# Attention, gated feed-forward, linear-attention blocks and a routed mixture of experts

A Trainium2 kernel in raw Bass, and a series of changes to it. Each change is traced through the code, then its result is given.

The kernel sends 4096 tokens of width 128 through an attention stage, a gated feed-forward stage, eight linear-attention blocks and a mixture of 64 experts with top-8 routing. Each stage opens a block in which every engine that it uses has its own instruction stream, and the streams are software-pipelined over chunks of 512 tokens, tiles of 128 or pairs of experts. The tensor engine writes eight PSUM banks, the scalar and vector engines read them, Pool works on SBUF, and the sync engine issues most of the plain loads. Within a block only semaphores order the engines: a producer increments a counter, mostly per chunk or tile, and a consumer waits for a count, mostly computed from the block, chunk or tile index. In stage_c a hardware loop over the blocks keeps these counters rising, with n = b * NC + c and NC = 8, and `x_ready` is carried in from stage_b already at 8.

## The kernel

This version passes the check below. Parts that the changes do not touch are left out, as marked.

~~~python
from contextlib import ExitStack
from types import SimpleNamespace
import concourse.bass as bass
from concourse import mybir
F32 = mybir.dt.float32
BF16 = mybir.dt.bfloat16
I32 = mybir.dt.int32
U32 = mybir.dt.uint32
ALU = mybir.AluOpType
ACT = mybir.ActivationFunctionType
AX = mybir.AxisListType
P = 128
D = 128
TOKENS = 8 * 512
TILE = 128
NT = TOKENS // TILE
CH = 512
NC = TOKENS // CH
TPC = CH // TILE
HEADS, HD = 16, 8
HIDDEN, NJ = 384, 3
BLOCKS = 8
FF, NF = 512, 4
E, TOPK, CAP, FE = 64, 8, 64, 96
PAIRS = E // 2
ROW = D + 2 * E
DUMP = TOKENS * TOPK
EXP_LN_SET = "natural_log_exp_and_others"
# ... lines 29 to 35 left out
def live(k, u, lag, n, unroll=2):
    return not isinstance(k, int) or 0 <= k * unroll + u - lag < n
# ... lines 38 to 48 left out
def beyond(t, n):
    return not isinstance(t, int) or t >= n
def constants(nc, k, a):
    with ExitStack() as ctx:
        s_zero = ctx.enter_context(nc.semaphore("c_zero"))
        s_sel = ctx.enter_context(nc.semaphore("c_sel"))
        s_iota = ctx.enter_context(nc.semaphore("c_iota"))
        s_eps = ctx.enter_context(nc.semaphore("c_eps"))
        block = ctx.enter_context(nc.Block())
        @block.gpsimd
        def _(pool):
            pool.memset(k.ident[:], 0.0).then_inc(s_zero, 1)
            pool.memset(k.tri[:], 1.0).then_inc(s_zero, 1)
            pool.memset(k.ones[:], 1.0).then_inc(s_zero, 1)
            pool.wait_ge(s_zero, 3)
            pool.affine_select(out=k.ident[:], in_=k.ident[:], compare_op=ALU.not_equal, fill=1.0,
                               base=0, pattern=[[-1, P]], channel_multiplier=1).then_inc(s_sel, 1)
            pool.affine_select(out=k.tri[:], in_=k.tri[:], compare_op=ALU.is_gt, fill=0.0,
                               base=0, pattern=[[1, P]], channel_multiplier=-1).then_inc(s_sel, 1)
            pool.iota(k.iota_p[:], pattern=[[0, 1]], base=0, channel_multiplier=1).then_inc(s_iota, 1)
            pool.iota(k.iota_c[:], pattern=[[1, CAP]], base=0, channel_multiplier=0).then_inc(s_iota, 1)
        @block.vector
        def _(dve):
            dve.memset(k.eps5[:], 1e-5).then_inc(s_eps, 1)
            dve.memset(k.zeros[:], 0.0).then_inc(s_eps, 1)
            dve.memset(k.eps6[:], 1e-6).then_inc(s_eps, 1)
            dve.memset(k.mhalf[:], -0.5).then_inc(s_eps, 1)
            dve.wait_ge(s_iota, 2)
            dve.tensor_copy(k.place_of[:].rearrange("p (c q) -> p c q", q=2),
                            k.iota_c[:].unsqueeze(2).to_broadcast([P, CAP, 2])).then_inc(s_eps, 1)
            dve.wait_ge(s_sel, 2)
            dve.tensor_reduce(k.parmask[:], k.ident[:].rearrange("p (m q) -> p q m", q=2), AX.X, ALU.add).then_inc(s_eps, 1)
            dve.tensor_copy(k.iota_pf[:], k.iota_p[:]).then_inc(s_eps, 1)
def cleared_later(nc, ctx, prefix):
    made = []
    def clear():
        nc.clear_and_free_semaphores(made)
        nc.all_engine_barrier()
    ctx.callback(clear)
    def sem(name):
        made.append(nc.alloc_semaphore(name=prefix + name))
        return made[-1]
    return sem
def stage_a(nc, k, a):
    with ExitStack() as ctx:
        sb = lambda n, s, t=F32: ctx.enter_context(nc.sbuf_tensor("a_" + n, s, t))
# ... lines 95 to 119 left out
        DEPTH = 9
        L_SC, L_PVP, L_PV, L_NORM, L_OT, L_FC, L_LN, L_XN, L_BACK = 1, 2, 3, 4, 5, 6, 7, 8, 9
        NDVE = 6
        @block.sync
        def _(sp):
            sp.dma_start(wqkv[:], a.wqkv).then_inc(w_in, 16)
            sp.dma_start(wfc[:], a.wfc).then_inc(w_in, 16)
            def step(kk, u):
                if live(kk, u, 0, NT):
                    g, t, r = lagged(kk, u, 0)
                    if beyond(t, 2):
                        sp.wait_ge(qkv_done, t - 1)
                    sp.dma_start(x_in[:, r, :], a.xt[:, bass.ds(t * TILE, TILE)]).then_inc(x_here[r], 16)
                if live(kk, u, L_FC, NT):
                    g, t, r = lagged(kk, u, L_FC)
                    if beyond(t, 2):
                        sp.wait_ge(dsem, (t - 2) * 2 + 1)
                    sp.dma_start(x_res[:, r, :], a.x[bass.ds(t * TILE, TILE), :]).then_inc(r_here[r], 16)
            steps(sp, NT, DEPTH, step)
# ... lines 139 to 210 left out
        def _(dve):
            def step(kk, u):
# ... lines 213 to 254 left out
                if live(kk, u, L_LN, NT):
# ... lines 256 to 258 left out
                    if beyond(t, 2):
                        dve.wait_ge(xn_done, t - 1)
                    dve.tensor_tensor(y[:, r, :], ps[6][:, 0:D], x_res[:, r, :], ALU.add).then_inc(dsem, 1)
                    dve.wait_ge(dsem, t * 2 + 1)
                    dve.bn_stats(st[:, r, :], y[:, r, :]).then_inc(dsem, 1)
                if live(kk, u, L_XN, NT):
                    g, t, r = lagged(kk, u, L_XN)
                    dve.wait_ge(rstd_done, t + 1)
                    if beyond(t, 2):
                        dve.wait_ge(back_done, t - 1)
                    if live(kk, u, L_LN, NT):
                        dve.wait_ge(dsem, lagged(kk, u, L_LN)[1] * 2 + 2)
                    dve.tensor_scalar(xn[:, r, :], y[:, r, :], mv[:, r, 0:1], rstd[:, r, :], ALU.subtract, ALU.mult).then_inc(xn_done, 1)
                if live(kk, u, L_LN, NT):
                    g, t, r = lagged(kk, u, L_LN)
                    if not live(kk, u, L_XN, NT):
                        dve.wait_ge(dsem, t * 2 + 2)
                    dve.bn_aggr(mv[:, r, :], st[:, r, :]).then_inc(stat_done, 1)
                if live(kk, u, 0, NT):
                    g, t, r = lagged(kk, u, 0)
# ... lines 279 to 288 left out
        def _(pool):
            def step(kk, u):
                if live(kk, u, L_PVP, NT):
                    g, t, r = lagged(kk, u, L_PVP)
                    pool.wait_ge(pvp_done, t + 1)
                    if beyond(t, 2):
                        pool.wait_ge(pv_done, t - 1)
                    h = HEADS // 2
                    pool.tensor_tensor(pvh[:, r, :, :], pv[:, r, 0:h, :], pv[:, r, h:2 * h, :], ALU.add).then_inc(half_done, 1)
                if live(kk, u, L_LN, NT):
                    g, t, r = lagged(kk, u, L_LN)
                    pool.wait_ge(stat_done, t + 1)
                    if beyond(t, 2):
                        pool.wait_ge(xn_done, t - 1)
                    pool.tensor_tensor(var[:, r, :], mv[:, r, 1:2], k.eps5[:, 0:1], ALU.add).then_inc(var_done, 1)
                    pool.wait_ge(var_done, t + 1)
                    pool.tensor_tensor(rstd[:, r, :], var[:, r, :], k.mhalf[:, 0:1], ALU.pow).then_inc(rstd_done, 1)
            steps(pool, NT, DEPTH, step)
def norm_set(nc, ctx, sem, name, fwd_bank, back_bank, eps, xn=None, ring=2):
    sb = lambda n, s, t=F32: ctx.enter_context(nc.sbuf_tensor(f"{name}_{n}", s, t))
    sem = lambda n, of=sem: of(f"{name[2:]}_{n}")
    return SimpleNamespace(
        fwd=fwd_bank, back=back_bank, eps=eps, ring=ring,
        mark=sb("mark", [P, 1]), y=sb("y", [P, 2, CH]), st=sb("st", [P, TPC, 6]), mv=sb("mv", [P, TPC, 2]),
        var=sb("var", [P, TPC]), rstd=sb("rstd", [P, 2, TPC]), xn=sb("xn", [P, 2, TPC, D]) if xn is None else xn,
        y_ready=sem("y_ready"), fwd_done=sem("fwd_done"), stat_done=sem("stat_done"),
        aggr_done=sem("aggr_done"), var_done=sem("var_done"), rstd_done=sem("rstd_done"),
        xn_done=sem("xn_done"), back_done=sem("back_done"),
    )
def older(n, c, ago):
    return n - ago + 1 if c >= ago else (n - c if not isinstance(n, int) else None)
def wait_older(eng, sem, n, c, ago):
    v = older(n, c, ago)
    if v is not None:
        eng.wait_ge(sem, v)
def norm_fwd(pe, k, L, n, c):
    pe.wait_ge(L.y_ready, n + 1)
    wait_older(pe, L.xn_done, n, c, 1)
    for j in range(TPC):
        mm = pe.transpose(L.fwd[:, j * D:(j + 1) * D], L.y[:, c % 2, j * D:(j + 1) * D], k.ident[:])
    mm.then_inc(L.fwd_done, 1)
def norm_stats(dve, k, L, n, c):
    dve.wait_ge(L.fwd_done, n + 1)
    for j in range(TPC):
        st = dve.bn_stats(L.st[:, j, :], L.fwd[:, j * D:(j + 1) * D])
    st.then_inc(L.stat_done, 1)
    dve.wait_ge(L.stat_done, n + 1)
    dve.tensor_copy(L.mark[:], L.st[:, 0, 0:1])
    for j in range(TPC):
        ag = dve.bn_aggr(L.mv[:, j, :], L.st[:, j, :])
    ag.then_inc(L.aggr_done, 1)
def norm_rstd(pool, k, L, n, c):
    pool.wait_ge(L.aggr_done, n + 1)
    pool.tensor_tensor(L.var[:], L.mv[:, :, 1], L.eps[:], ALU.add).then_inc(L.var_done, 1)
    pool.wait_ge(L.var_done, n + 1)
    pool.tensor_tensor(L.rstd[:, c % 2, :], L.var[:], k.mhalf[:], ALU.pow).then_inc(L.rstd_done, 1)
def norm_apply(dve, k, L, n, c):
    dve.wait_ge(L.rstd_done, n + 1)
    wait_older(dve, L.back_done, n, c, L.ring)
    for j in range(TPC):
        ts = dve.tensor_scalar(L.xn[:, c % L.ring, j, :], L.fwd[:, j * D:(j + 1) * D], L.mv[:, j, 0:1],
                               L.rstd[:, c % 2, j:j + 1], ALU.subtract, ALU.mult)
    ts.then_inc(L.xn_done, 1)
def norm_back(pe, k, L, n, c, read, ahead=0):
    pe.wait_ge(L.xn_done, n + 1)
    if ahead:
        pe.wait_ge(read, n + ahead)
    else:
        wait_older(pe, read, n, c, 1)
    for j in range(TPC):
        mm = pe.transpose(L.back[:, j * D:(j + 1) * D], L.xn[:, c % L.ring, j, :], k.ident[:])
    mm.then_inc(L.back_done, 1)
def stage_b(nc, k, a):
    with ExitStack() as ctx:
        sb = lambda n, s, t=F32: ctx.enter_context(nc.sbuf_tensor("b_" + n, s, t))
        sem = cleared_later(nc, ctx, "b_")
        wint = sb("wint", [P, 3 * HIDDEN], I32)
        w = sb("w", [P, 3 * HIDDEN])
# ... lines 367 to 371 left out
        L = norm_set(nc, ctx, sem, "b_ln", ps[5], ps[6], k.eps5)
        out_done = k.x_ready
        block = ctx.enter_context(nc.Block())
        DEPTH = 4
        at = lambda c: slice(c * CH, (c + 1) * CH)
        @block.sync
        def _(sp):
            sp.dma_start(wint[:], a.wffn).then_inc(w_in, 16)
        @block.tensor
        def _(pe):
            pe.wait_ge(w_done, 1)
            for s in range(NC + DEPTH):
# ... lines 384 to 395 left out
                if 0 <= s - 1 < NC:
                    c = s - 1
                    if c >= 1:
                        pe.wait_ge(L.y_ready, c)
                    for j in range(NJ):
                        pe.wait_ge(h_done, NJ * c + j + 1)
# ... lines 402 to 407 left out
        def _(act):
            for s in range(NC + DEPTH):
                if s < NC:
                    for j in range(NJ):
                        m = NJ * s + j
                        act.wait_ge(gate_done, m + 1)
                        if m >= 2:
                            act.wait_ge(h_done, m - 1)
                        act.activation(sg[:, m % 2, :], ps[m % 2][:], ACT.Silu).then_inc(silu_done, 1)
                if 0 <= s - 3 < NC:
                    c = s - 3
                    act.wait_ge(L.back_done, c + 1)
                    act.activation(k.xt[:, at(c)], L.back[:], ACT.Copy).then_inc(out_done, 1)
        @block.vector
        def _(dve):
            dve.wait_ge(w_in, 16)
            dve.tensor_scalar(w[:], wint[:], 1.0 / 127.0, None, ALU.mult).then_inc(w_done, 1)
            for s in range(NC + DEPTH):
                if 0 <= s - 3 < NC:
                    norm_apply(dve, k, L, s - 3, s - 3)
                if s < NC:
                    for j in range(NJ):
                        m = NJ * s + j
                        dve.wait_ge(silu_done, m + 1)
                        dve.wait_ge(up_done, m + 1)
                        if s >= 2:
                            dve.wait_ge(down_done, s - 1)
                        dve.tensor_tensor(h[:, s % 2, j, :], sg[:, m % 2, :], ps[2 + m % 2][:], ALU.mult).then_inc(h_done, 1)
                if 0 <= s - 2 < NC:
                    norm_stats(dve, k, L, s - 2, s - 2)
                if 0 <= s - 1 < NC:
                    c = s - 1
                    dve.wait_ge(down_done, c + 1)
                    if c >= 2:
                        dve.wait_ge(L.fwd_done, c - 1)
                    dve.tensor_tensor(L.y[:, c % 2, :], ps[4][:], k.xt[:, at(c)], ALU.add).then_inc(L.y_ready, 1)
        @block.gpsimd
        def _(pool):
            for s in range(NC + DEPTH):
                if 0 <= s - 2 < NC:
                    norm_rstd(pool, k, L, s - 2, s - 2)
                if 0 <= s - 4 < NC:
                    c = s - 4
                    pool.wait_ge(out_done, c + 1)
                    pool.tensor_copy(k.xt0[:, at(c)], k.xt[:, at(c)]).then_inc(copied, 1)
def stage_c(nc, k, a):
    with ExitStack() as ctx:
        sb = lambda n, s, t=F32: ctx.enter_context(nc.sbuf_tensor("c_" + n, s, t))
# ... lines 456 to 467 left out
         lz_done, z_done, qz_done, wokv_done, wo_done, g1_done, x1_done, hp_done, hg_done, w2_done, g2_done) = map(
            sem, "w1_in w2_in b1p_done q_done k_done v_done eq_done ek_done emin_done qf_done kf_done kv_done "
                 "lz_done z_done qz_done wokv_done wo_done g1_done x1_done hp_done hg_done w2_done g2_done".split())
        ps = k.ps
        x_ready = k.x_ready
        cleared, contrib = sem("cleared"), k.contrib.rearrange("(p r) d -> p (r d)", p=P)
        L1 = norm_set(nc, ctx, sem, "c_ln1", ps[1], ps[2], k.eps6)
        L2 = norm_set(nc, ctx, sem, "c_ln2", ps[6], ps[7], k.eps6)
        block = ctx.enter_context(nc.Block())
        at = lambda c: slice(c * CH, (c + 1) * CH)
        vec = lambda i: w2[:, O_V + i:O_V + i + 1]
        BO, B1, B2, S_LN1, B_LN1, S_LN2, B_LN2 = 0, 1, 5, 6, 7, 8, 9
        DEPTH = 6
        @block.sync
        def _(sp):
            with sp.Fori(0, BLOCKS) as b:
                sp.wait_ge(kv_done, b * NC)
                sp.dma_start(w1[:], a.w1[bass.ds(b * P, P), :]).then_inc(w1_in, 16)
                sp.wait_ge(x_ready, b * NC + NC)
                sp.dma_start(w2[:], a.w2[bass.ds(b * P, P), :]).then_inc(w2_in, 16)
                for i in range(2):
                    sp.dma_start(contrib[:, bass.ds(b * 4096 + i * 2048, 2048)], k.zeros[:]).then_inc(cleared, 16)
            sp.wait_ge(cleared, BLOCKS * 32)
        @block.tensor
        def _(pe):
            with pe.Fori(0, BLOCKS) as b:
                pe.wait_ge(w1_in, b * 16 + 16)
                for c in range(NC):
                    n = b * NC + c
                    pe.wait_ge(x_ready, n + 1)
                    wait_older(pe, tq_done, n, c, 2)
                    pe.matmul(ps[c % 2][:], w1[:, 0:D], k.xt[:, at(c)], start=True, stop=True).then_inc(q_done, 1)
                    wait_older(pe, kf_done, n, c, 2)
                    pe.matmul(ps[2 + c % 2][:], w1[:, D:2 * D], k.xt[:, at(c)], start=True, stop=True).then_inc(k_done, 1)
                    wait_older(pe, kv_done, n, c, 2)
                    pe.matmul(ps[4 + c % 2][:], w1[:, 2 * D:3 * D], k.xt[:, at(c)], start=True, stop=True).then_inc(v_done, 1)
                pe.wait_ge(w2_in, b * 16 + 16)
                pe.wait_ge(kv_done, b * NC + NC)
                for s in range(NC + DEPTH):
                    c, n = s, b * NC + s
                    if c < NC:
                        pe.wait_ge(wokv_done, n + 1)
                        pe.wait_ge(qz_done, n + 1)
                        wait_older(pe, g1_done, n, c, 1)
                        pe.matmul(ps[0][:], wo_kv[:, c % 2, :], qz[:, at(c)], start=True, stop=True).then_inc(wo_done, 1)
                    c, n = s - 1, b * NC + (s - 1)
                    if 0 <= c < NC:
                        norm_fwd(pe, k, L1, n, c)
                    c, n = s - 2, b * NC + (s - 2)
                    if 0 <= c < NC:
                        norm_back(pe, k, L1, n, c, x1_done)
                    c, n = s - 3, b * NC + (s - 3)
                    if 0 <= c < NC:
                        pe.wait_ge(x1_done, n + 1)
                        for j in range(NF):
                            pe.wait_ge(hg_done, n * NF + max(j - 1, 0))
                            pe.matmul(ps[3 + j % 2][:], w2[:, O_W1 + j * P:O_W1 + (j + 1) * P], k.xt[:, at(c)],
                                      start=True, stop=True).then_inc(hp_done, 1)
                    c, n = s - 5, b * NC + (s - 5)
                    if 0 <= c < NC:
                        norm_fwd(pe, k, L2, n, c)
                    c, n = s - 4, b * NC + (s - 4)
                    if 0 <= c < NC:
                        wait_older(pe, g2_done, n, c, 1)
                        for j in range(NF):
                            pe.wait_ge(hg_done, n * NF + j + 1)
                            mm = pe.matmul(ps[5][:], w2[:, O_W2 + j * D:O_W2 + (j + 1) * D], h[:, c % 2, j, :],
                                           start=j == 0, stop=j == NF - 1)
                        mm.then_inc(w2_done, 1)
                    c, n = s - 6, b * NC + (s - 6)
                    if 0 <= c < NC:
                        norm_back(pe, k, L2, n, c, x_ready, ahead=NC)
        @block.scalar
        def _(act):
            with act.Fori(0, BLOCKS) as b:
                act.preload_act_table_set(EXP_LN_SET)
                act.wait_ge(w1_in, b * 16 + 16)
                for s in range(NC + 1):
                    c, n = s, b * NC + s
                    if c < NC:
                        act.wait_ge(q_done, n + 1)
                        wait_older(act, qf_done, n, c, 2)
                        act.activation(eq[:, c % 2, :], ps[c % 2][:], ACT.Exp, bias=w1[:, 3 * D:3 * D + 1]).then_inc(eq_done, 1)
                        if c == 0:
                            act.wait_ge(b1p_done, b + 1)
                        act.activation(tq[:, c % 2, :], ps[c % 2][:], ACT.Identity, bias=b1p[:, 0:1]).then_inc(tq_done, 1)
                        act.wait_ge(k_done, n + 1)
                        wait_older(act, kf_done, n, c, 2)
                        act.activation(ek[:, c % 2, :], ps[2 + c % 2][:], ACT.Exp, bias=w1[:, 3 * D + 1:3 * D + 2]).then_inc(ek_done, 1)
                    c, n = s - 1, b * NC + (s - 1)
                    if 0 <= c:
                        act.wait_ge(kf_done, n + 1)
                        act.activation(lz[:, c % 2, :], qf[:, c % 2, :], ACT.Ln, bias=k.eps6[:, 0:1], scale=ksum[:, c:c + 1]).then_inc(lz_done, 1)
                        act.wait_ge(lz_done, n + 1)
                        wait_older(act, qz_done, n, c, 2)
                        act.activation(z[:, c % 2, :], lz[:, c % 2, :], ACT.Exp, scale=-1.0).then_inc(z_done, 1)
                act.wait_ge(w2_in, b * 16 + 16)
                for s in range(NC + DEPTH):
                    c, n = s, b * NC + s
                    if c < NC:
                        act.wait_ge(wo_done, n + 1)
                        wait_older(act, L1.y_ready, n, c, 2)
                        act.activation(g1[:, c % 2, :], ps[0][:], ACT.Gelu_apprx_tanh, bias=vec(BO)).then_inc(g1_done, 1)
                    c, n = s - 2, b * NC + (s - 2)
                    if 0 <= c < NC:
                        act.wait_ge(L1.back_done, n + 1)
                        act.activation(k.xt[:, at(c)], L1.back[:], ACT.Identity, bias=vec(B_LN1), scale=vec(S_LN1)).then_inc(x1_done, 1)
                    c, n = s - 3, b * NC + (s - 3)
                    if 0 <= c < NC:
                        wait_older(act, w2_done, n, c, 2)
                        for j in range(NF):
                            act.wait_ge(hp_done, n * NF + j + 1)
                            act.activation(h[:, c % 2, j, :], ps[3 + j % 2][:], ACT.Gelu_apprx_tanh, bias=vec(B1 + j)).then_inc(hg_done, 1)
                    c, n = s - 4, b * NC + (s - 4)
                    if 0 <= c < NC:
                        act.wait_ge(w2_done, n + 1)
                        wait_older(act, L2.y_ready, n, c, 2)
                        act.activation(g2[:, c % 2, :], ps[5][:], ACT.Gelu_apprx_tanh, bias=vec(B2)).then_inc(g2_done, 1)
                    c, n = s - 6, b * NC + (s - 6)
                    if 0 <= c < NC:
                        act.wait_ge(L2.back_done, n + 1)
                        act.activation(k.xt[:, at(c)], L2.back[:], ACT.Identity, bias=vec(B_LN2), scale=vec(S_LN2)).then_inc(x_ready, 1)
        @block.vector
        def _(dve):
            with dve.Fori(0, BLOCKS) as b:
                dve.wait_ge(w1_in, b * 16 + 16)
                dve.tensor_scalar(b1p[:], w1[:, 3 * D:3 * D + 2], 1.0, None, ALU.add).then_inc(b1p_done, 1)
                for c in range(NC):
                    n = b * NC + c
                    dve.wait_ge(eq_done, n + 1)
                    dve.tensor_scalar(eq[:, c % 2, :], eq[:, c % 2, :], 1.0, -1.0, ALU.min, ALU.add).then_inc(emin_done, 1)
                    dve.wait_ge(ek_done, n + 1)
                    dve.tensor_scalar(ek[:, c % 2, :], ek[:, c % 2, :], 1.0, None, ALU.min).then_inc(emin_done, 1)
                    dve.wait_ge(emin_done, n * 2 + 1)
                    dve.wait_ge(tq_done, n + 1)
                    wait_older(dve, qz_done, n, c, 2)
                    dve.scalar_tensor_tensor(qf[:, c % 2, :], eq[:, c % 2, :], 1.0, tq[:, c % 2, :], ALU.add, ALU.max).then_inc(qf_done, 1)
                    dve.wait_ge(emin_done, n * 2 + 2)
                    dve.scalar_tensor_tensor(kf[:, c % 2, :], ps[2 + c % 2][:], b1p[:, 1:2], ek[:, c % 2, :], ALU.add, ALU.max,
                                             accum_out=ksum[:, c:c + 1]).then_inc(kf_done, 1)
                    dve.wait_ge(kf_done, n + 1)
                    dve.wait_ge(v_done, n + 1)
                    dve.scalar_tensor_tensor(kv[:], ps[4 + c % 2][:], w1[:, 3 * D + 2:3 * D + 3], kf[:, c % 2, :], ALU.add, ALU.mult,
                                             accum_out=kvsum[:, c:c + 1]).then_inc(kv_done, 1)
                dve.wait_ge(w2_in, b * 16 + 16)
                dve.wait_ge(kv_done, b * NC + NC)
                for s in range(NC + DEPTH):
                    c, n = s, b * NC + s
                    if c < NC:
                        wait_older(dve, wo_done, n, c, 2)
                        dve.tensor_scalar(wo_kv[:, c % 2, :], w2[:, 0:D], kvsum[:, c:c + 1], None, ALU.mult).then_inc(wokv_done, 1)
                    c, n = s - 2, b * NC + (s - 2)
                    if 0 <= c < NC:
                        norm_apply(dve, k, L1, n, c)
                    c, n = s - 1, b * NC + (s - 1)
                    if 0 <= c < NC:
                        norm_stats(dve, k, L1, n, c)
                    c, n = s - 6, b * NC + (s - 6)
                    if 0 <= c < NC:
                        norm_apply(dve, k, L2, n, c)
                    c, n = s - 5, b * NC + (s - 5)
                    if 0 <= c < NC:
                        norm_stats(dve, k, L2, n, c)
        @block.gpsimd
        def _(pool):
            with pool.Fori(0, BLOCKS) as b:
                for c in range(NC):
                    n = b * NC + c
                    pool.wait_ge(z_done, n + 1)
                    pool.tensor_tensor(qz[:, at(c)], qf[:, c % 2, :], z[:, c % 2, :], ALU.mult).then_inc(qz_done, 1)
                for s in range(NC + DEPTH):
                    c, n = s, b * NC + s
                    if c < NC:
                        pool.wait_ge(g1_done, n + 1)
                        wait_older(pool, L1.fwd_done, n, c, 2)
                        pool.tensor_tensor(L1.y[:, c % 2, :], g1[:, c % 2, :], k.xt[:, at(c)], ALU.add).then_inc(L1.y_ready, 1)
                    c, n = s - 1, b * NC + (s - 1)
                    if 0 <= c < NC:
                        norm_rstd(pool, k, L1, n, c)
                    c, n = s - 4, b * NC + (s - 4)
                    if 0 <= c < NC:
                        pool.wait_ge(g2_done, n + 1)
                        wait_older(pool, L2.fwd_done, n, c, 2)
                        pool.tensor_tensor(L2.y[:, c % 2, :], g2[:, c % 2, :], k.xt[:, at(c)], ALU.add).then_inc(L2.y_ready, 1)
                    c, n = s - 5, b * NC + (s - 5)
                    if 0 <= c < NC:
                        norm_rstd(pool, k, L2, n, c)
def stage_d_route(nc, k, a):
    with ExitStack() as ctx:
        sb = lambda n, s, t=F32: ctx.enter_context(nc.sbuf_tensor("d_" + n, s, t))
        sem = cleared_later(nc, ctx, "d_")
        FAR = 8192.0
# ... lines 660 to 675 left out
        L = norm_set(nc, ctx, sem, "d_ln", ps[5], ps[6], k.eps5, xn=row[:, :, :, 0:D], ring=4)
# ... lines 677 to 686 left out
        STEPS = NC + 6
        @block.sync
        def _(sp):
            sp.dma_start(ws[:], a.ws).then_inc(w_in, 16)
            sp.dma_start(wsd[:], a.wsd).then_inc(w_in, 16)
            for c in range(NC):
                sp.wait_ge(row_done, 2 * c + 2)
                sp.dma_start(k.rows[c * CH:(c + 1) * CH, :].rearrange("(j p) w -> p j w", p=P), row[:, c % 4, :, :])\
                    .then_inc(rows_out[c % 4], 16)
            for i in range(4):
                sp.wait_ge(rows_out[i], 16 * (NC // 4))
# ... lines 698 to 751 left out
        def _(act):
            for s in range(STEPS):
                c = s - 2
                if 0 <= c < NC:
                    act.wait_ge(lg_done, c + 1)
                    if c >= 2:
                        act.wait_ge(mask_done, c - 1)
                    act.activation(lg[:, c % 2, :, :], ps[0][:, 0:TPC * E].rearrange("p (j e) -> p j e", e=E), ACT.Copy).then_inc(lgc_done, 1)
                    act.wait_ge(gate_done, c + 1)
                    if c >= 1:
                        act.wait_ge(hs_done, c)
                    act.activation(sg[:], ps[1][0:FE, :], ACT.Silu).then_inc(silu_done, 1)
                c = s - 1
                if 0 <= c < NC:
                    act.wait_ge(L.back_done, c + 1)
                    if c >= 2:
                        act.wait_ge(up_done, c - 1)
                    act.activation(zt[:, c % 2, :], L.back[:], ACT.Copy).then_inc(zt_done, 1)
                c = s - 3
                if 0 <= c < NC:
                    act.wait_ge(sh_done, c + 1)
                    if c >= 2:
                        act.wait_ge(em_done, c - 1)
                    act.activation(ex[:, c % 2, :, :], sh[:, c % 2, :, :], ACT.Exp).then_inc(ex_done, 1)
# ... lines 776 to 859 left out
        def _(pool):
            for t in range(NT):
                pool.memset(pay[:, t, 0:1], float(t))
                pool.memset(pay[:, t, 3:4], float(t % TPC))
            pool.memset(pay[:, :, 2:3], 1.0)
            pool.tensor_copy(pay[:, :, 1], k.iota_pf[:].to_broadcast([P, NT])).then_inc(pay_done, 1)
            for s in range(STEPS):
                c = s
                if c < NC:
                    if c >= 2:
                        pool.wait_ge(L.fwd_done, c - 1)
                    pool.tensor_tensor(L.y[:, c % 2, :], k.xt0[:, at(c)], k.xt[:, at(c)], ALU.add).then_inc(L.y_ready, 1)
                    norm_rstd(pool, k, L, c, c)
def stage_d_experts(nc, k, a):
    U = 4
    with ExitStack() as ctx:
        sb = lambda n, s, t=F32: ctx.enter_context(nc.sbuf_tensor("e_" + n, s, t))
        sem = cleared_later(nc, ctx, "e_")
        sems = lambda n: [sem(f"{n}{i}") for i in range(U)]
        tab = sb("tab", [P, PAIRS, 4])
        tok, tok8, none, dest0 = (sb(n, [P, PAIRS]) for n in ("tok", "tok8", "none", "dest0"))
        token = sb("token", [P, PAIRS], I32)
        idx, dest = sb("idx", [P, U, 1], I32), sb("dest", [P, U, 1], I32)
        got = sb("got", [P, U, ROW])
        picks, pick = sb("picks", [P, U, 2, 2]), sb("pick", [P, U, 2])
        wgu, wd = sb("wgu", [P, U, 2, 2 * FE]), sb("wd", [FE, U, 2, D])
        xb = sb("xb", [P, 2, P])
        sg, h = sb("sg", [FE, 2, P]), sb("h", [FE, 2, 2, P])
        y = sb("y", [P, U, D])
        FARROW = 65536.0
# ... lines 890 to 894 left out
        DEPTH = 5
        L_GOT, L_GU, L_Y, L_SC = 2, 3, 4, 5
        @block.sync
        def _(sp):
            def step(kk, u):
                if live(kk, u, 0, PAIRS, U):
                    g, t, r = lagged(kk, u, 0, U)
                    if beyond(t, U):
                        sp.wait_ge(yp_done, t - U + 1)
                    sp.dma_start(wgu[:, r, :, :], a.wgu[bass.ds(t * P, P), :].rearrange("p (h w) -> p h w", h=2)).then_inc(w_in[r], 16)
                    sp.dma_start(wd[:, r, :, :], a.wd[bass.ds(t * FE, FE), :].rearrange("p (h w) -> p h w", h=2)).then_inc(w_in[r], 16)
            steps(sp, PAIRS, DEPTH, step, U)
        @block.gpsimd
        def _(pool):
            def step(kk, u):
                if live(kk, u, 0, PAIRS, U):
                    g, t, r = lagged(kk, u, 0, U)
                    pool.wait_ge(idx_done, t + 1)
                    if beyond(t, U):
                        pool.wait_ge(tr_done, t - U + 1)
                        pool.wait_ge(picks_done, t - U + 1)
                    pool.indirect_dma_start(got[:, r, :], None, k.rows, bass.IndirectOffsetOnAxis(ap=idx[:, r, :], axis=0)).then_inc(g_in[r], 16)
                if live(kk, u, L_SC, PAIRS, U):
                    g, t, r = lagged(kk, u, L_SC, U)
                    pool.wait_ge(dest_done, t + 1)
                    pool.wait_ge(y_done, t + 1)
                    pool.indirect_dma_start(k.contrib, bass.IndirectOffsetOnAxis(ap=dest[:, r, :], axis=0), y[:, r, :], None,
                                            bounds_check=DUMP - 1, oob_is_err=False).then_inc(s_out[r], 16)
            steps(pool, PAIRS, DEPTH, step, U, rolled=False)
            for i in range(U):
                pool.wait_ge(s_out[i], 16 * (PAIRS // U))
        @block.tensor
        def _(pe):
            def step(kk, u):
                if live(kk, u, L_GOT, PAIRS, U):
                    g, t, r = lagged(kk, u, L_GOT, U)
                    pe.wait_ge(g_in[r], g * 16 + 16)
                    if beyond(t, 1):
# ... lines 933 to 955 left out
        def _(act):
            def step(kk, u):
                if live(kk, u, L_Y, PAIRS, U):
                    g, t, r = lagged(kk, u, L_Y, U)
                    act.wait_ge(yp_done, t + 1)
                    act.wait_ge(pick_done, t + 1)
                    if beyond(t, U):
                        act.wait_ge(s_out[r], g * 16)
                    act.activation(y[:, r, :], ps[3 + r % 2][:, 0:D], ACT.Copy, scale=pick[:, r, 0:1]).then_inc(y_done, 1)
                if live(kk, u, L_GU, PAIRS, U):
                    g, t, r = lagged(kk, u, L_GU, U)
                    act.wait_ge(gu_done, t + 1)
                    if beyond(t, 2):
                        act.wait_ge(h_done, t - 1)
                    act.activation(sg[:, r % 2, :], ps[1 + r % 2][0:FE, 0:P], ACT.Silu).then_inc(silu_done, 1)
                if live(kk, u, L_GOT, PAIRS, U):
                    g, t, r = lagged(kk, u, L_GOT, U)
                    act.wait_ge(tr_done, t + 1)
                    if beyond(t, 2):
                        act.wait_ge(gu_done, t - 1)
                    act.activation(xb[:, r % 2, :], ps[0][:, 0:P], ACT.Copy).then_inc(xb_done, 1)
            steps(act, PAIRS, DEPTH, step, U)
        @block.vector
        def _(dve):
# ... lines 980 to 991 left out
            chain(dve.scalar_tensor_tensor(dest0[:], tab[:, :, 3], -float(TOPK), tok8[:], ALU.mult, ALU.add))
            def step(kk, u):
                if live(kk, u, 0, PAIRS, U):
                    g, t, r = lagged(kk, u, 0, U)
                    if beyond(t, U):
                        dve.wait_ge(g_in[r], g * 16)
                    dve.tensor_copy(idx[:, r, :], token[:, bass.ds(t, 1)]).then_inc(idx_done, 1)
                if live(kk, u, L_GOT, PAIRS, U):
                    g, t, r = lagged(kk, u, L_GOT, U)
# ... lines 1001 to 1011 left out
                    dve.wait_ge(pick_done, t + 1)
                    dve.tensor_tensor(dest[:, r, :], pick[:, r, 1:2], dest0[:, bass.ds(t, 1)], ALU.add).then_inc(dest_done, 1)
                if live(kk, u, L_GU, PAIRS, U):
                    g, t, r = lagged(kk, u, L_GU, U)
# ... lines 1016 to 1018 left out
                    for e in range(2):
                        cols = slice(e * CAP, (e + 1) * CAP)
                        i = dve.tensor_tensor(h[:, r % 2, e, e:P:2], sg[:, r % 2, cols], ps[1 + r % 2][0:FE, P + e * CAP:P + (e + 1) * CAP], ALU.mult)
                    i.then_inc(h_done, 1)
            steps(dve, PAIRS, DEPTH, step, U)
def stage_d_sum(nc, k, a):
    U = 4
    with ExitStack() as ctx:
        sb = lambda n, s, t=F32: ctx.enter_context(nc.sbuf_tensor("f_" + n, s, t))
        sem = cleared_later(nc, ctx, "f_")
        sems = lambda n: [sem(f"{n}{i}") for i in range(U)]
        st, mv, var, rstd, mark = sb("st", [P, 2, 6]), sb("mv", [P, 4, 2]), sb("var", [P, 2, 1]), sb("rstd", [P, 4, 1]), sb("mark", [P, 1])
        con = sb("con", [P, U, TOPK, D])
        tot, y, out = sb("tot", [P, 2, D]), sb("y", [P, 4, D]), sb("out", [P, U, D])
        c_in, o_out = sems("c_in"), sems("o_out")
        clean = sem("clean")
        (tot_done, y_done, st_done, mv_done, var_done, rstd_done, out_done) = map(
            sem, "tot_done y_done st_done mv_done var_done rstd_done out_done".split())
        block = ctx.enter_context(nc.Block())
        DEPTH = 4
        L_SUM, L_OUT = 2, 3
        contrib = k.contrib.rearrange("(t r) d -> t (r d)", r=TOPK)
        @block.sync
        def _(sp):
            def step(kk, u):
                if live(kk, u, 0, NT, U):
                    g, t, r = lagged(kk, u, 0, U)
                    if beyond(t, U):
                        sp.wait_ge(tot_done, t - U + 1)
                    sp.dma_start(con[:, r, :, :].rearrange("p r d -> p (r d)"), contrib[bass.ds(t * P, P), :]).then_inc(c_in[r], 16)
            steps(sp, NT, DEPTH, step, U)
        @block.scalar
        def _(act):
            def step(kk, u):
                if live(kk, u, L_OUT, NT, U):
                    g, t, r = lagged(kk, u, L_OUT, U)
                    act.wait_ge(out_done, t + 1)
                    act.dma_start(a.out[bass.ds(t * P, P), :], out[:, r, :]).then_inc(o_out[r], 16)
            steps(act, NT, DEPTH, step, U)
            for i in range(U):
                act.wait_ge(o_out[i], 16 * (NT // U))
        @block.vector
        def _(dve):
            dve.memset(mv[:], 0.0).then_inc(clean, 1)
            dve.wait_ge(clean, 1)
            def step(kk, u):
                if live(kk, u, L_OUT, NT, U):
                    g, t, r = lagged(kk, u, L_OUT, U)
                    dve.wait_ge(rstd_done, t + 1)
                    if beyond(t, U):
                        dve.wait_ge(o_out[r], g * 16)
                    dve.tensor_scalar(out[:, r, :], y[:, r, :], mv[:, r, 0:1], rstd[:, r, :], ALU.subtract, ALU.mult).then_inc(out_done, 1)
                if live(kk, u, L_SUM, NT, U):
                    g, t, r = lagged(kk, u, L_SUM, U)
                    dve.wait_ge(c_in[r], g * 16 + 16)
                    if beyond(t, 2):
                        dve.wait_ge(y_done, t - 1)
                    dve.tensor_reduce(tot[:, r % 2, :], con[:, r, :, :].rearrange("p r d -> p d r"), AX.X, ALU.add).then_inc(tot_done, 1)
                    dve.wait_ge(tot_done, t + 1)
                    if beyond(t, U):
                        dve.wait_ge(out_done, t - U + 1)
                    dve.tensor_tensor(y[:, r, :], tot[:, r % 2, :], k.base[:, bass.ds(t, 1), :].rearrange("p o d -> p (o d)"), ALU.add).then_inc(y_done, 1)
                    dve.wait_ge(y_done, t + 1)
                    if beyond(t, 2):
                        dve.wait_ge(mv_done, t - 1)
                    dve.bn_stats(st[:, r % 2, :], y[:, r, :]).then_inc(st_done, 1)
                    dve.wait_ge(st_done, t + 1)
                    dve.tensor_copy(mark[:], st[:, r % 2, 0:1])
                    dve.bn_aggr(mv[:, r, :], st[:, r % 2, :]).then_inc(mv_done, 1)
            steps(dve, NT, DEPTH, step, U)
        @block.gpsimd
        def _(pool):
            def step(kk, u):
                if live(kk, u, L_SUM, NT, U):
                    g, t, r = lagged(kk, u, L_SUM, U)
                    pool.wait_ge(mv_done, t + 1)
                    if beyond(t, 2):
                        pool.wait_ge(rstd_done, t - 1)
                    pool.tensor_tensor(var[:, r % 2, :], mv[:, r, 1:2], k.eps5[:, 0:1], ALU.add).then_inc(var_done, 1)
                    if beyond(t, U):
                        pool.wait_ge(out_done, t - U + 1)
                    pool.wait_ge(var_done, t + 1)
                    pool.tensor_tensor(rstd[:, r, :], var[:, r % 2, :], k.mhalf[:, 0:1], ALU.pow).then_inc(rstd_done, 1)
            steps(pool, NT, DEPTH, step, U)
def build(nc, a):
# ... lines 1104 to 1112 left out
def shared(nc, ctx):
    sb = lambda n, s, t=F32: ctx.enter_context(nc.sbuf_tensor(n, s, t))
    return SimpleNamespace(
        ps=[ctx.enter_context(nc.psum_tensor(f"bank{i}", [P, 512], F32)) for i in range(8)],
# ... lines 1117 to 1123 left out
        rows=nc.dram_tensor("rows", [TOKENS, ROW], F32).ap(),
        contrib=nc.dram_tensor("contrib", [DUMP, D], F32).ap(),
        x_ready=ctx.enter_context(nc.semaphore("x_ready")),
# ... lines 1127 to 1154 left out
def kernel(**inputs):
# ... lines 1156 to 1160 left out
    a = {n: nc.dram_tensor("in_" + n, v.shape, mybir.dt.from_np(v.dtype), kind="ExternalInput").ap() for n, v in arrays.items()}
    a["out"] = nc.dram_tensor("out_0", [TOKENS, D], F32, kind="ExternalOutput").ap()
# ... lines 1163 to 1166 left out
~~~

## The check

Each version is built for the chip and then run in the instruction-level simulator with its race detector on. The run must end, and the outputs must be finite and agree with the reference within bounds. A version can fail by a data race (a PSUM bank conflict among them), a semaphore race, a deadlock, NaN or inf, wrong values, a read of memory that it has not written, or a refusal by the build. The simulator fills memory that was never written with NaN and refuses most reads of bytes that still belong to an earlier tile.

## Change 1, to the kernel above

~~~diff
--- before.py
+++ after.py
@@ -349,12 +349,9 @@
         ts = dve.tensor_scalar(L.xn[:, c % L.ring, j, :], L.fwd[:, j * D:(j + 1) * D], L.mv[:, j, 0:1],
                                L.rstd[:, c % 2, j:j + 1], ALU.subtract, ALU.mult)
     ts.then_inc(L.xn_done, 1)
-def norm_back(pe, k, L, n, c, read, ahead=0):
+def norm_back(pe, k, L, n, c, read):
     pe.wait_ge(L.xn_done, n + 1)
-    if ahead:
-        pe.wait_ge(read, n + ahead)
-    else:
-        wait_older(pe, read, n, c, 1)
+    wait_older(pe, read, n, c, 1)
     for j in range(TPC):
         mm = pe.transpose(L.back[:, j * D:(j + 1) * D], L.xn[:, c % L.ring, j, :], k.ident[:])
     mm.then_inc(L.back_done, 1)
@@ -474,34 +471,36 @@
         L1 = norm_set(nc, ctx, sem, "c_ln1", ps[1], ps[2], k.eps6)
         L2 = norm_set(nc, ctx, sem, "c_ln2", ps[6], ps[7], k.eps6)
         block = ctx.enter_context(nc.Block())
+        begin = lambda eng, *sems: [eng.sem_inc(s, NC) for s in sems]
         at = lambda c: slice(c * CH, (c + 1) * CH)
         vec = lambda i: w2[:, O_V + i:O_V + i + 1]
         BO, B1, B2, S_LN1, B_LN1, S_LN2, B_LN2 = 0, 1, 5, 6, 7, 8, 9
         DEPTH = 6
         @block.sync
         def _(sp):
-            with sp.Fori(0, BLOCKS) as b:
+            with sp.Fori(1, BLOCKS + 1) as b:
                 sp.wait_ge(kv_done, b * NC)
-                sp.dma_start(w1[:], a.w1[bass.ds(b * P, P), :]).then_inc(w1_in, 16)
-                sp.wait_ge(x_ready, b * NC + NC)
-                sp.dma_start(w2[:], a.w2[bass.ds(b * P, P), :]).then_inc(w2_in, 16)
+                sp.dma_start(w1[:], a.w1[bass.ds(b * P - P, P), :]).then_inc(w1_in, 16)
+                sp.wait_ge(x_ready, b * NC)
+                sp.dma_start(w2[:], a.w2[bass.ds(b * P - P, P), :]).then_inc(w2_in, 16)
                 for i in range(2):
-                    sp.dma_start(contrib[:, bass.ds(b * 4096 + i * 2048, 2048)], k.zeros[:]).then_inc(cleared, 16)
+                    sp.dma_start(contrib[:, bass.ds((b - 1) * 4096 + i * 2048, 2048)], k.zeros[:]).then_inc(cleared, 16)
             sp.wait_ge(cleared, BLOCKS * 32)
         @block.tensor
         def _(pe):
-            with pe.Fori(0, BLOCKS) as b:
-                pe.wait_ge(w1_in, b * 16 + 16)
+            begin(pe, q_done, k_done, v_done, wo_done, w2_done, *[hp_done] * NF, L1.fwd_done, L1.back_done, L2.fwd_done, L2.back_done)
+            with pe.Fori(1, BLOCKS + 1) as b:
+                pe.wait_ge(w1_in, b * 16)
                 for c in range(NC):
                     n = b * NC + c
-                    pe.wait_ge(x_ready, n + 1)
+                    pe.wait_ge(x_ready, n - NC + 1)
                     wait_older(pe, tq_done, n, c, 2)
                     pe.matmul(ps[c % 2][:], w1[:, 0:D], k.xt[:, at(c)], start=True, stop=True).then_inc(q_done, 1)
                     wait_older(pe, kf_done, n, c, 2)
                     pe.matmul(ps[2 + c % 2][:], w1[:, D:2 * D], k.xt[:, at(c)], start=True, stop=True).then_inc(k_done, 1)
                     wait_older(pe, kv_done, n, c, 2)
                     pe.matmul(ps[4 + c % 2][:], w1[:, 2 * D:3 * D], k.xt[:, at(c)], start=True, stop=True).then_inc(v_done, 1)
-                pe.wait_ge(w2_in, b * 16 + 16)
+                pe.wait_ge(w2_in, b * 16)
                 pe.wait_ge(kv_done, b * NC + NC)
                 for s in range(NC + DEPTH):
                     c, n = s, b * NC + s
@@ -536,12 +535,13 @@
                         mm.then_inc(w2_done, 1)
                     c, n = s - 6, b * NC + (s - 6)
                     if 0 <= c < NC:
-                        norm_back(pe, k, L2, n, c, x_ready, ahead=NC)
+                        norm_back(pe, k, L2, n, c, x_ready)
         @block.scalar
         def _(act):
-            with act.Fori(0, BLOCKS) as b:
+            begin(act, eq_done, tq_done, ek_done, lz_done, z_done, g1_done, x1_done, *[hg_done] * NF, g2_done)
+            with act.Fori(1, BLOCKS + 1) as b:
                 act.preload_act_table_set(EXP_LN_SET)
-                act.wait_ge(w1_in, b * 16 + 16)
+                act.wait_ge(w1_in, b * 16)
                 for s in range(NC + 1):
                     c, n = s, b * NC + s
                     if c < NC:
@@ -561,7 +561,7 @@
                         act.wait_ge(lz_done, n + 1)
                         wait_older(act, qz_done, n, c, 2)
                         act.activation(z[:, c % 2, :], lz[:, c % 2, :], ACT.Exp, scale=-1.0).then_inc(z_done, 1)
-                act.wait_ge(w2_in, b * 16 + 16)
+                act.wait_ge(w2_in, b * 16)
                 for s in range(NC + DEPTH):
                     c, n = s, b * NC + s
                     if c < NC:
@@ -589,8 +589,11 @@
                         act.activation(k.xt[:, at(c)], L2.back[:], ACT.Identity, bias=vec(B_LN2), scale=vec(S_LN2)).then_inc(x_ready, 1)
         @block.vector
         def _(dve):
-            with dve.Fori(0, BLOCKS) as b:
-                dve.wait_ge(w1_in, b * 16 + 16)
+            begin(dve, *[emin_done] * 2, qf_done, kf_done, kv_done, wokv_done)
+            for L in (L1, L2):
+                begin(dve, L.stat_done, L.aggr_done, L.xn_done)
+            with dve.Fori(1, BLOCKS + 1) as b:
+                dve.wait_ge(w1_in, b * 16)
                 dve.tensor_scalar(b1p[:], w1[:, 3 * D:3 * D + 2], 1.0, None, ALU.add).then_inc(b1p_done, 1)
                 for c in range(NC):
                     n = b * NC + c
@@ -609,7 +612,7 @@
                     dve.wait_ge(v_done, n + 1)
                     dve.scalar_tensor_tensor(kv[:], ps[4 + c % 2][:], w1[:, 3 * D + 2:3 * D + 3], kf[:, c % 2, :], ALU.add, ALU.mult,
                                              accum_out=kvsum[:, c:c + 1]).then_inc(kv_done, 1)
-                dve.wait_ge(w2_in, b * 16 + 16)
+                dve.wait_ge(w2_in, b * 16)
                 dve.wait_ge(kv_done, b * NC + NC)
                 for s in range(NC + DEPTH):
                     c, n = s, b * NC + s
@@ -630,7 +633,8 @@
                         norm_stats(dve, k, L2, n, c)
         @block.gpsimd
         def _(pool):
-            with pool.Fori(0, BLOCKS) as b:
+            begin(pool, qz_done, *(m for L in (L1, L2) for m in (L.y_ready, L.var_done, L.rstd_done)))
+            with pool.Fori(1, BLOCKS + 1) as b:
                 for c in range(NC):
                     n = b * NC + c
                     pool.wait_ge(z_done, n + 1)
~~~

The change makes stage_c count blocks from 1, raises most of its semaphores by NC-based amounts through begin, and drops the ahead argument of norm_back. Two things are to be checked: whether norm_back for L2 waits on x_ready until the previous read of L2.back has ended, and whether the count that the scalar engine awaits on b1p_done is one that the vector engine has reached in that block.

For `L2`, `norm_back` now calls `wait_older(pe, read, n, c, 1)` with `x_ready` as `read`. `older` gives n for c >= 1 and `n - c`, which is b * 8, for c = 0. Stage_b left `x_ready` at 8 and each block adds 8. Once the scalar engine has made the read before chunk c of block b, the count is 8 + (b - 1) * 8 + c = n, so the wait names the end of that read.

`b1p_done` appears in no `begin` list, and the vector engine adds 1 to it per block. In block b = 1 it stands at 1, while the scalar engine runs `act.wait_ge(b1p_done, b + 1)` and asks for 2. The activation into `eq` precedes that wait; those into `tq` and `ek` follow it.

The vector engine passes `eq_done` at 9 and reaches `dve.wait_ge(ek_done, n + 1)`. With n = 8 it needs 9, and `ek_done` holds the 8 from `begin`. The ninth increment lies behind the scalar engine's wait. The second `b1p_done` increment lies in the vector engine's pass b = 2, behind this one. Neither engine can move.

Verdict: it deadlocks.

Result: the version deadlocked.

~~~text
DeadlockException: Deadlock detected!
simulate(): machine quiescent with 20 timeline(s) still parked — deadlock:
  Core 0: DVE waits for ACT, ACT waits for DVE.
  The program has branches, so an instruction said to be still to come may never run.
  Core 0: DVE is stuck at I-3248 (TensorScalarPtr, kernel.py:603): c_ek_done (Sem113) is 8 and must be >= 9. ACT I-2879 (Activation, kernel.py:556) would add 1, but comes 2 instructions after I-2876, where ACT is stuck; 7 more instructions would add to it.
  Core 0: ACT is stuck at I-2876 (Activation, kernel.py:553): c_b1p_done (Sem108) is 1 and must be >= 2. DVE I-3240 (TensorScalarPtr, kernel.py:597) adds 1 on each pass of its loop, and DVE is stuck in that loop at I-3248.
  Core 0: SP is stuck at I-8044 (FusedRegOps, just before kernel.py:483): c_kv_done (Sem117)
~~~

## Change 2, to the kernel above

~~~diff
--- before.py
+++ after.py
@@ -561,7 +561,7 @@
                         act.wait_ge(lz_done, n + 1)
                         wait_older(act, qz_done, n, c, 2)
                         act.activation(z[:, c % 2, :], lz[:, c % 2, :], ACT.Exp, scale=-1.0).then_inc(z_done, 1)
-                act.wait_ge(w2_in, b * 16 + 16)
+                act.wait_ge(w2_in, b * 16)
                 for s in range(NC + DEPTH):
                     c, n = s, b * NC + s
                     if c < NC:
~~~

The change lowers the count that the scalar engine awaits on w2_in in stage_c from b * 16 + 16 to b * 16. Two things are to be checked: whether the wait on wo_done orders the block's w2 load before the first activation that reads vec(BO), and whether every later read of w2 by the scalar engine ends before the next block's load overwrites it.

`w2_in` gains 16 per block, from one load. The tensor engine runs `pe.wait_ge(w2_in, b * 16 + 16)` before the loop whose first matmul raises `wo_done`; the Trainium skill, page "DMA: Bandwidth & Descriptors", states that the full 16 means all data has landed. `wo_done` gains 8 per block from that matmul alone. The scalar engine's first activation with `vec(BO)` follows `act.wait_ge(wo_done, n + 1)` with n = b * 8, a count that only block b's first matmul reaches. So the load has landed before `w2` is read, and every later scalar read in the block follows that wait.

In each chunk the scalar engine reads `w2` in eight activations. Their signals form one chain: `g1_done`, the `L1` semaphores, `x1_done`, four pairs of `hp_done` and `hg_done`, `w2_done`, `g2_done`, the `L2` semaphores, `x_ready`. The four pairs overlap, but the matmuls that raise `w2_done` await all four `hg_done` counts, and each other link is awaited by the next, so a chunk's `x_ready` increment follows all eight reads.

The load for block b + 1 waits for `x_ready` at (b + 1) * 8 + 8: the 8 from stage_b and 8 from each of blocks 0 to b. No read is outstanding when `w2` is overwritten.

Verdict: it passes the check.

Result: the version passed the check.

## Change 3, on top of change 2

~~~diff
--- before.py
+++ after.py
@@ -349,12 +349,9 @@
         ts = dve.tensor_scalar(L.xn[:, c % L.ring, j, :], L.fwd[:, j * D:(j + 1) * D], L.mv[:, j, 0:1],
                                L.rstd[:, c % 2, j:j + 1], ALU.subtract, ALU.mult)
     ts.then_inc(L.xn_done, 1)
-def norm_back(pe, k, L, n, c, read, ahead=0):
+def norm_back(pe, k, L, n, c, read):
     pe.wait_ge(L.xn_done, n + 1)
-    if ahead:
-        pe.wait_ge(read, n + ahead)
-    else:
-        wait_older(pe, read, n, c, 1)
+    wait_older(pe, read, n, c, 1)
     for j in range(TPC):
         mm = pe.transpose(L.back[:, j * D:(j + 1) * D], L.xn[:, c % L.ring, j, :], k.ident[:])
     mm.then_inc(L.back_done, 1)
@@ -474,19 +471,20 @@
         L1 = norm_set(nc, ctx, sem, "c_ln1", ps[1], ps[2], k.eps6)
         L2 = norm_set(nc, ctx, sem, "c_ln2", ps[6], ps[7], k.eps6)
         block = ctx.enter_context(nc.Block())
+        begin = lambda eng, *sems: [eng.sem_inc(s, NC) for s in sems]
         at = lambda c: slice(c * CH, (c + 1) * CH)
         vec = lambda i: w2[:, O_V + i:O_V + i + 1]
         BO, B1, B2, S_LN1, B_LN1, S_LN2, B_LN2 = 0, 1, 5, 6, 7, 8, 9
         DEPTH = 6
         @block.sync
         def _(sp):
-            with sp.Fori(0, BLOCKS) as b:
+            with sp.Fori(1, BLOCKS + 1) as b:
                 sp.wait_ge(kv_done, b * NC)
-                sp.dma_start(w1[:], a.w1[bass.ds(b * P, P), :]).then_inc(w1_in, 16)
-                sp.wait_ge(x_ready, b * NC + NC)
-                sp.dma_start(w2[:], a.w2[bass.ds(b * P, P), :]).then_inc(w2_in, 16)
+                sp.dma_start(w1[:], a.w1[bass.ds(b * P - P, P), :]).then_inc(w1_in, 16)
+                sp.wait_ge(x_ready, b * NC)
+                sp.dma_start(w2[:], a.w2[bass.ds(b * P - P, P), :]).then_inc(w2_in, 16)
                 for i in range(2):
-                    sp.dma_start(contrib[:, bass.ds(b * 4096 + i * 2048, 2048)], k.zeros[:]).then_inc(cleared, 16)
+                    sp.dma_start(contrib[:, bass.ds((b - 1) * 4096 + i * 2048, 2048)], k.zeros[:]).then_inc(cleared, 16)
             sp.wait_ge(cleared, BLOCKS * 32)
         @block.tensor
         def _(pe):
@@ -501,7 +499,7 @@
                     pe.matmul(ps[2 + c % 2][:], w1[:, D:2 * D], k.xt[:, at(c)], start=True, stop=True).then_inc(k_done, 1)
                     wait_older(pe, kv_done, n, c, 2)
                     pe.matmul(ps[4 + c % 2][:], w1[:, 2 * D:3 * D], k.xt[:, at(c)], start=True, stop=True).then_inc(v_done, 1)
-                pe.wait_ge(w2_in, b * 16 + 16)
+                pe.wait_ge(w2_in, b * 16)
                 pe.wait_ge(kv_done, b * NC + NC)
                 for s in range(NC + DEPTH):
                     c, n = s, b * NC + s
@@ -536,12 +534,13 @@
                         mm.then_inc(w2_done, 1)
                     c, n = s - 6, b * NC + (s - 6)
                     if 0 <= c < NC:
-                        norm_back(pe, k, L2, n, c, x_ready, ahead=NC)
+                        norm_back(pe, k, L2, n, c, x_ready)
         @block.scalar
         def _(act):
-            with act.Fori(0, BLOCKS) as b:
+            begin(act, eq_done, tq_done, ek_done, lz_done, z_done, g1_done, x1_done, *[hg_done] * NF, g2_done)
+            with act.Fori(1, BLOCKS + 1) as b:
                 act.preload_act_table_set(EXP_LN_SET)
-                act.wait_ge(w1_in, b * 16 + 16)
+                act.wait_ge(w1_in, b * 16)
                 for s in range(NC + 1):
                     c, n = s, b * NC + s
                     if c < NC:
@@ -549,7 +548,7 @@
                         wait_older(act, qf_done, n, c, 2)
                         act.activation(eq[:, c % 2, :], ps[c % 2][:], ACT.Exp, bias=w1[:, 3 * D:3 * D + 1]).then_inc(eq_done, 1)
                         if c == 0:
-                            act.wait_ge(b1p_done, b + 1)
+                            act.wait_ge(b1p_done, b)
                         act.activation(tq[:, c % 2, :], ps[c % 2][:], ACT.Identity, bias=b1p[:, 0:1]).then_inc(tq_done, 1)
                         act.wait_ge(k_done, n + 1)
                         wait_older(act, kf_done, n, c, 2)
@@ -589,8 +588,11 @@
                         act.activation(k.xt[:, at(c)], L2.back[:], ACT.Identity, bias=vec(B_LN2), scale=vec(S_LN2)).then_inc(x_ready, 1)
         @block.vector
         def _(dve):
-            with dve.Fori(0, BLOCKS) as b:
-                dve.wait_ge(w1_in, b * 16 + 16)
+            begin(dve, *[emin_done] * 2, qf_done, kf_done, kv_done, wokv_done)
+            for L in (L1, L2):
+                begin(dve, L.stat_done, L.aggr_done, L.xn_done)
+            with dve.Fori(1, BLOCKS + 1) as b:
+                dve.wait_ge(w1_in, b * 16)
                 dve.tensor_scalar(b1p[:], w1[:, 3 * D:3 * D + 2], 1.0, None, ALU.add).then_inc(b1p_done, 1)
                 for c in range(NC):
                     n = b * NC + c
@@ -609,7 +611,7 @@
                     dve.wait_ge(v_done, n + 1)
                     dve.scalar_tensor_tensor(kv[:], ps[4 + c % 2][:], w1[:, 3 * D + 2:3 * D + 3], kf[:, c % 2, :], ALU.add, ALU.mult,
                                              accum_out=kvsum[:, c:c + 1]).then_inc(kv_done, 1)
-                dve.wait_ge(w2_in, b * 16 + 16)
+                dve.wait_ge(w2_in, b * 16)
                 dve.wait_ge(kv_done, b * NC + NC)
                 for s in range(NC + DEPTH):
                     c, n = s, b * NC + s
@@ -630,7 +632,8 @@
                         norm_stats(dve, k, L2, n, c)
         @block.gpsimd
         def _(pool):
-            with pool.Fori(0, BLOCKS) as b:
+            begin(pool, qz_done, *(m for L in (L1, L2) for m in (L.y_ready, L.var_done, L.rstd_done)))
+            with pool.Fori(1, BLOCKS + 1) as b:
                 for c in range(NC):
                     n = b * NC + c
                     pool.wait_ge(z_done, n + 1)
~~~

The change makes the sync, scalar, vector and Pool loops of stage_c count from 1 with semaphores raised through begin, and lowers the tensor engine's w2_in wait while its loop still counts from 0. Two things are to be checked: whether q_done, wo_done and L1.fwd_done reach the counts awaited elsewhere, and whether the tensor engine's waits on tq_done, kv_done and w2_in cover the data it touches.

The tensor engine still counts from b = 0 and calls no `begin`, so `q_done`, `wo_done` and `L1.fwd_done` start at 0 and gain 8 per pass. The scalar engine starts with n = 8 and awaits `q_done` at 9, which pass 0 cannot supply. It parks there, and the vector engine parks on `eq_done` at 9. In the last block the scalar engine would ask for 72 of 64 increments, a second fault, but a parked engine stops nothing while the tensor engine can run.

It can. In pass 0 its waits on `tq_done` and `kf_done` ask for at most 6, and those on `kv_done` for at most 8; `begin` has already put 8 in each. It overwrites the PSUM banks unread, then passes `pe.wait_ge(w2_in, b * 16)` at 0.

At s = 0 it asks `wokv_done` and `qz_done` for 1 and finds 8. The matmul into `ps[0]` then loads `wo_kv[:, c % 2, :]` as its stationary operand. The vector engine writes `wo_kv` only after `kv_done` reaches 16, so stage_c has put nothing in those bytes and the read is refused. On a chip, stale bytes would be multiplied.

Verdict: it reads memory that it has not written, or goes out of bounds.

Result: the version read memory that it had not written, or went out of bounds.

~~~text
RuntimeError: Attempt to read data for sbuf tensor c_wo_kv (id: 67) accessed memory that's potentially conflicting with
  - a_y (line 94, 
~~~

## Change 4, on top of change 2

~~~diff
--- before.py
+++ after.py
@@ -349,12 +349,9 @@
         ts = dve.tensor_scalar(L.xn[:, c % L.ring, j, :], L.fwd[:, j * D:(j + 1) * D], L.mv[:, j, 0:1],
                                L.rstd[:, c % 2, j:j + 1], ALU.subtract, ALU.mult)
     ts.then_inc(L.xn_done, 1)
-def norm_back(pe, k, L, n, c, read, ahead=0):
+def norm_back(pe, k, L, n, c, read):
     pe.wait_ge(L.xn_done, n + 1)
-    if ahead:
-        pe.wait_ge(read, n + ahead)
-    else:
-        wait_older(pe, read, n, c, 1)
+    wait_older(pe, read, n, c, 1)
     for j in range(TPC):
         mm = pe.transpose(L.back[:, j * D:(j + 1) * D], L.xn[:, c % L.ring, j, :], k.ident[:])
     mm.then_inc(L.back_done, 1)
@@ -474,34 +471,36 @@
         L1 = norm_set(nc, ctx, sem, "c_ln1", ps[1], ps[2], k.eps6)
         L2 = norm_set(nc, ctx, sem, "c_ln2", ps[6], ps[7], k.eps6)
         block = ctx.enter_context(nc.Block())
+        begin = lambda eng, *sems: [eng.sem_inc(s, NC) for s in sems]
         at = lambda c: slice(c * CH, (c + 1) * CH)
         vec = lambda i: w2[:, O_V + i:O_V + i + 1]
         BO, B1, B2, S_LN1, B_LN1, S_LN2, B_LN2 = 0, 1, 5, 6, 7, 8, 9
         DEPTH = 6
         @block.sync
         def _(sp):
-            with sp.Fori(0, BLOCKS) as b:
+            with sp.Fori(1, BLOCKS + 1) as b:
                 sp.wait_ge(kv_done, b * NC)
-                sp.dma_start(w1[:], a.w1[bass.ds(b * P, P), :]).then_inc(w1_in, 16)
-                sp.wait_ge(x_ready, b * NC + NC)
-                sp.dma_start(w2[:], a.w2[bass.ds(b * P, P), :]).then_inc(w2_in, 16)
+                sp.dma_start(w1[:], a.w1[bass.ds(b * P - P, P), :]).then_inc(w1_in, 16)
+                sp.wait_ge(x_ready, b * NC)
+                sp.dma_start(w2[:], a.w2[bass.ds(b * P - P, P), :]).then_inc(w2_in, 16)
                 for i in range(2):
-                    sp.dma_start(contrib[:, bass.ds(b * 4096 + i * 2048, 2048)], k.zeros[:]).then_inc(cleared, 16)
+                    sp.dma_start(contrib[:, bass.ds((b - 1) * 4096 + i * 2048, 2048)], k.zeros[:]).then_inc(cleared, 16)
             sp.wait_ge(cleared, BLOCKS * 32)
         @block.tensor
         def _(pe):
-            with pe.Fori(0, BLOCKS) as b:
-                pe.wait_ge(w1_in, b * 16 + 16)
+            begin(pe, q_done, k_done, v_done, wo_done, w2_done, *[hp_done] * NF, L1.fwd_done, L1.back_done, L2.fwd_done, L2.back_done)
+            with pe.Fori(1, BLOCKS + 1) as b:
+                pe.wait_ge(w1_in, b * 16)
                 for c in range(NC):
                     n = b * NC + c
-                    pe.wait_ge(x_ready, n + 1)
+                    pe.wait_ge(x_ready, n - NC + 1)
                     wait_older(pe, tq_done, n, c, 2)
                     pe.matmul(ps[c % 2][:], w1[:, 0:D], k.xt[:, at(c)], start=True, stop=True).then_inc(q_done, 1)
                     wait_older(pe, kf_done, n, c, 2)
                     pe.matmul(ps[2 + c % 2][:], w1[:, D:2 * D], k.xt[:, at(c)], start=True, stop=True).then_inc(k_done, 1)
                     wait_older(pe, kv_done, n, c, 2)
                     pe.matmul(ps[4 + c % 2][:], w1[:, 2 * D:3 * D], k.xt[:, at(c)], start=True, stop=True).then_inc(v_done, 1)
-                pe.wait_ge(w2_in, b * 16 + 16)
+                pe.wait_ge(w2_in, b * 16)
                 pe.wait_ge(kv_done, b * NC + NC)
                 for s in range(NC + DEPTH):
                     c, n = s, b * NC + s
@@ -536,12 +535,13 @@
                         mm.then_inc(w2_done, 1)
                     c, n = s - 6, b * NC + (s - 6)
                     if 0 <= c < NC:
-                        norm_back(pe, k, L2, n, c, x_ready, ahead=NC)
+                        norm_back(pe, k, L2, n, c, x_ready)
         @block.scalar
         def _(act):
-            with act.Fori(0, BLOCKS) as b:
+            begin(act, eq_done, tq_done, ek_done, lz_done, z_done, g1_done, x1_done, *[hg_done] * NF, g2_done)
+            with act.Fori(1, BLOCKS + 1) as b:
                 act.preload_act_table_set(EXP_LN_SET)
-                act.wait_ge(w1_in, b * 16 + 16)
+                act.wait_ge(w1_in, b * 16)
                 for s in range(NC + 1):
                     c, n = s, b * NC + s
                     if c < NC:
@@ -549,7 +549,7 @@
                         wait_older(act, qf_done, n, c, 2)
                         act.activation(eq[:, c % 2, :], ps[c % 2][:], ACT.Exp, bias=w1[:, 3 * D:3 * D + 1]).then_inc(eq_done, 1)
                         if c == 0:
-                            act.wait_ge(b1p_done, b + 1)
+                            act.wait_ge(b1p_done, b)
                         act.activation(tq[:, c % 2, :], ps[c % 2][:], ACT.Identity, bias=b1p[:, 0:1]).then_inc(tq_done, 1)
                         act.wait_ge(k_done, n + 1)
                         wait_older(act, kf_done, n, c, 2)
@@ -589,8 +589,11 @@
                         act.activation(k.xt[:, at(c)], L2.back[:], ACT.Identity, bias=vec(B_LN2), scale=vec(S_LN2)).then_inc(x_ready, 1)
         @block.vector
         def _(dve):
-            with dve.Fori(0, BLOCKS) as b:
-                dve.wait_ge(w1_in, b * 16 + 16)
+            begin(dve, *[emin_done] * 2, qf_done, kf_done, kv_done, wokv_done)
+            for L in (L1, L2):
+                begin(dve, L.stat_done, L.aggr_done, L.xn_done)
+            with dve.Fori(1, BLOCKS + 1) as b:
+                dve.wait_ge(w1_in, b * 16)
                 dve.tensor_scalar(b1p[:], w1[:, 3 * D:3 * D + 2], 1.0, None, ALU.add).then_inc(b1p_done, 1)
                 for c in range(NC):
                     n = b * NC + c
@@ -609,7 +612,7 @@
                     dve.wait_ge(v_done, n + 1)
                     dve.scalar_tensor_tensor(kv[:], ps[4 + c % 2][:], w1[:, 3 * D + 2:3 * D + 3], kf[:, c % 2, :], ALU.add, ALU.mult,
                                              accum_out=kvsum[:, c:c + 1]).then_inc(kv_done, 1)
-                dve.wait_ge(w2_in, b * 16 + 16)
+                dve.wait_ge(w2_in, b * 16)
                 dve.wait_ge(kv_done, b * NC + NC)
                 for s in range(NC + DEPTH):
                     c, n = s, b * NC + s
@@ -630,7 +633,8 @@
                         norm_stats(dve, k, L2, n, c)
         @block.gpsimd
         def _(pool):
-            with pool.Fori(0, BLOCKS) as b:
+            begin(pool, qz_done, *(m for L in (L1, L2) for m in (L.y_ready, L.var_done, L.rstd_done)))
+            with pool.Fori(1, BLOCKS + 1) as b:
                 for c in range(NC):
                     n = b * NC + c
                     pool.wait_ge(z_done, n + 1)
~~~

The change makes all five loops of stage_c count blocks from 1, raises their semaphores through begin, rebases the b1p_done and w2_in waits and drops the ahead argument of norm_back. Two things are to be checked: whether each semaphore counted by n, hg_done and emin_done included, starts at the offset its waits assume, and whether the waits on x_ready, which begin does not raise, name the same events as before.

The first chunk of block 1 has n = 8, so a semaphore with one increment per chunk must start at 8. `begin` adds NC = 8 per listed name, on the engine that later increments it. `hp_done` and `hg_done`, with four increments per chunk, are listed NF = 4 times and start at 32; the first waits for a finished result ask for 33. `emin_done` is listed twice and starts at 16; its first waits ask for 17 and 18. `kv_done` starts at 8, so the sync engine's wait at b * 8 passes in block 1 and asks for all eight products of block 1 in block 2.

`b1p_done`, `w1_in` and `w2_in` are not raised. They gain 1, 16 and 16 per block, and the waits at b, b * 16 and b * 16 name the current block's own writes.

`x_ready` arrives from stage_b at 8. The tensor engine asks for n - 8 + 1, which is 1 for the first input chunk. The sync engine asks for b * 8, every chunk of the preceding stage or block. `norm_back` for `L2` asks for n = 8 + (b - 1) * 8 + c, the count after the previous read of `L2.back`.

Verdict: it passes the check.

Result: the version passed the check.

## Change 5, on top of change 4

~~~diff
--- before.py
+++ after.py
@@ -561,7 +561,7 @@
                         act.wait_ge(lz_done, n + 1)
                         wait_older(act, qz_done, n, c, 2)
                         act.activation(z[:, c % 2, :], lz[:, c % 2, :], ACT.Exp, scale=-1.0).then_inc(z_done, 1)
-                act.wait_ge(w2_in, b * 16)
+                act.wait_ge(w2_in, b * 16 + 16)
                 for s in range(NC + DEPTH):
                     c, n = s, b * NC + s
                     if c < NC:
~~~

The change raises the count that the scalar engine awaits on w2_in in stage_c from b * 16 to b * 16 + 16, in a loop where b runs from 1. Two things are to be checked: whether the sync engine can bring w2_in to that count without x_ready increments that follow this wait, and whether the w2 that the activations then read is the current block's.

In pass b = 1 the sync engine loads `w1`, finds `x_ready` at the 8 left by stage_b, and loads `w2`, which brings `w2_in` to 16. In pass b = 2 it gets past `kv_done` at 16, since those products need nothing behind the scalar engine's `w2_in` wait. It then stops at `sp.wait_ge(x_ready, b * NC)`, which asks for 16. The scalar engine in block 1 runs `act.wait_ge(w2_in, b * 16 + 16)` and asks for 32. The eight `x_ready` increments it owes come from the `L2.back` activations after that wait. So `w2_in` needs the second load, the load needs `x_ready` at 16, and those increments need `w2_in` at 32.

The other engines drain into the same circle. `g1_done` stays at the 8 from `begin`, and Pool and the tensor engine's second `wo_done` matmul both await 9. The vector engine awaits `L1.fwd_done` at 9, which lies behind that matmul.

As for the contents, a count of 32 names the load that replaces block 1's `w2` with block 2's. In block 8 the wait would ask for 144 of 128, a second fault that lies beyond this stop in block 1.

Verdict: it deadlocks.

Result: the version deadlocked.

~~~text
DeadlockException: Deadlock detected!
simulate(): machine quiescent with 19 timeline(s) still parked — deadlock:
  core 0 I-2398: parked on DeviceAcquire { device: Engine { engine: PE, component: WAIT_STAGE }, role: OTHER, parts: DeviceParts { mask: 65535, mode: 0 } }
  core 0 I-2398: parked on SemWait { wait: SyncWait { sync_type: semaphore, id: 123, ant_name: Some("c_g1_done"), wait_mode: sem_ge_reg, wait_value: None, wait_reg: Some("PE_tmp_2326") }, receive_overhead_ns: 29 }
  core 0 I-2400: parked on DeviceAcquire { device: Engine { engine: PE, component: WAIT_STAGE }, role: OTHER, parts: DeviceParts { mask: 65535, mode: 0 } }
[cut]
~~~
